# A change to a kernel

A Trainium2 kernel in raw Bass. Each change is traced through the code before it is run; then its result is given, and at the end why.

## The inputs

From the reference program:

~~~python
kernel_name = 'mk_vit_tower_cls_d4_tok_img768_r4_af86bf'
~~~

The reference program's inputs, by name, type and shape:

~~~text
x: float32 [64, 64, 64, 3]
cls_tok: float32 [1, 1, 192]
L0_tok_W: float32 [768, 192]
L0_tok_b: float32 [192]
L0_tok_pos_emb: float32 [16, 192]
L0_attn_qkv_w: float32 [576, 192]
L0_attn_qkv_b: float32 [576]
L0_attn_proj_w: float32 [192, 192]
L0_attn_proj_b: float32 [192]
L0_attn_q_norm_w: float32 [16]
L0_attn_k_norm_w: float32 [16]
L0_ffn_norm1_w: float32 [192]
L0_ffn_w_qkv: float32 [192, 1152]
L0_ffn_w_out: float32 [768, 192]
L0_ffn_norm2_w: float32 [192]
L0_ffn_w_router: float32 [192, 16]
L0_ffn_w_gate_up: float32 [16, 192, 768]
L0_ffn_w_down: float32 [16, 384, 192]
L1_attn_A_real: float32 [192, 64]
L1_attn_A_imag: float32 [192, 64]
L1_attn_B_mat: float32 [192, 64]
L1_attn_C_mat: float32 [192, 64]
L1_attn_log_delta: float32 [192]
L1_ffn_w1: float32 [768, 192]
L1_ffn_b1: float32 [768]
L1_ffn_alpha_w1: float32 [768]
L1_ffn_alpha_a1: float32 [192]
L1_ffn_w2: float32 [192, 768]
L1_ffn_b2: float32 [192]
L1_ffn_alpha_w2: float32 [192]
L1_ffn_alpha_a2: float32 [768]
L2_attn_qkv_w: float32 [576, 192]
L2_attn_qkv_b: float32 [576]
L2_attn_qkv_B: float32 [576, 192]
L2_attn_proj_w: float32 [192, 192]
L2_attn_proj_b: float32 [192]
L2_attn_proj_B: float32 [192, 192]
L2_ffn_moe0_W1: float32 [192, 768]
L2_ffn_moe0_b1: float32 [768]
L2_ffn_moe0_W2: float32 [768, 192]
L2_ffn_moe0_b2: float32 [192]
L2_ffn_A1_W: float32 [5, 192, 768]
L2_ffn_A1_b: float32 [5, 768]
L2_ffn_A2_W: float32 [5, 768, 192]
L2_ffn_A2_b: float32 [5, 192]
L2_ffn_G_W: float32 [6, 192, 2]
L2_ffn_mids: int32 [64]
L3_attn_sp_w: float32 [16, 192]
L3_attn_sp_b: float32 [16]
L3_attn_in_w: float32 [576, 192]
L3_attn_in_b: float32 [576]
L3_attn_out_w: float32 [192, 192]
L3_attn_out_b: float32 [192]
L3_attn_qw: float32 []
L3_ffn_Wg: float32 [192, 4]
L3_ffn_bg: float32 [4]
L3_ffn_W1: float32 [4, 192, 768]
L3_ffn_b1: float32 [4, 768]
L3_ffn_W2: float32 [4, 768, 192]
L3_ffn_b2: float32 [4, 192]
~~~

## The kernel

This version passes the check below. Parts that the changes do not touch are left out, as marked.

~~~python
from contextlib import ExitStack
import numpy as np
import concourse.bass as bass
from concourse import mybir
from concourse.alu_op_type import AluOpType as ALU
F32 = mybir.dt.float32
BF16 = mybir.dt.bfloat16
I32 = mybir.dt.int32
U32 = mybir.dt.uint32
ACT = mybir.ActivationFunctionType
AX_X = mybir.AxisListType.X
B = 64
NP = 16
N = NP + 1
T = B * N
D = 192
HD = 96
HN = 12
HW = 16
HH = HN // 2
NC = 4
IC = B // NC
CW = IC * N
GI = 8
GPC = IC // GI
NG = B // GI
GW = GI * N
SLOT = 32
# ... lines 29 to 46 left out
class Env:
# ... lines 48 to 59 left out
    def idle_products(self, n, bank, width=512):
        for _ in range(n):
            self.nc.tensor.matmul(self.ps[bank][:, 0:width], self.ident, self.con[:, 0:width], start=True, stop=True)
# ... lines 63 to 75 left out
def cols(env, name):
    a, n = COLS[name]
    return env.vec[:, a:a + n]
def chunk(ap3, c):
    return ap3[:, :, c * CW:(c + 1) * CW]
class Norm:
    def __init__(self, env, name, x, done, counts, var_banks=(1,) * NC, left=0):
        self.env, self.x, self.done, self.counts, self.var_banks = env, x, done, counts, list(var_banks)
# ... lines 84 to 92 left out
    def mean(self, pe, c):
# ... lines 94 to 101 left out
        nc, env = self.env.nc, self.env
# ... lines 103 to 105 left out
    def centre(self, dve, c):
        nc, env = self.env.nc, self.env
        dve.wait_ge(self.mean_ready, c + 1)
        nc.vector.tensor_tensor(chunk(self.x, c), chunk(env.h, c), env.ps[self.mean_bank][0:HD, None, 0:CW].broadcast_to([HD, 2, CW]),
                                ALU.subtract).then_inc(self.centred, 1)
    def square(self, act, c):
        nc, env = self.env.nc, self.env
        act.wait_ge(self.centred, c + 1)
        if c >= 2:
            act.wait_ge(self.var_ready, c - 1)
        nc.scalar.activation(env.sq[:, c % 2], chunk(self.x, c), ACT.Square).then_inc(self.squared, 1)
    def var(self, pe, c):
        nc, env = self.env.nc, self.env
# ... lines 119 to 126 left out
    def rstd(self, act, c):
        nc, env = self.env.nc, self.env
        act.wait_ge(self.var_ready, c + 1)
        if c >= 2:
            act.wait_ge(self.ready, c - 1)
        nc.scalar.activation(env.rs[:, c % 2], env.ps[self.var_banks[c]][0:HD, 0:CW], ACT.Ln, bias=env.ln_eps[0:HD, :]).then_inc(self.log_var, 1)
        act.wait_ge(self.log_var, c + 1)
        nc.scalar.activation(env.rs[:, c % 2], env.rs[:, c % 2], ACT.Exp, scale=-0.5).then_inc(self.rstd_ready, 1)
    def scale(self, dve, c):
        nc, env = self.env.nc, self.env
        dve.wait_ge(self.rstd_ready, c + 1)
        nc.vector.tensor_tensor(chunk(self.x, c), chunk(self.x, c), env.rs[:, c % 2, None, :].broadcast_to([HD, 2, CW]),
                                ALU.mult).then_inc(self.ready, 1)
    def overlapped(self, first, second, engine, start, stop=NC, begun=False):
# ... lines 141 to 146 left out
class Weights:
    def __init__(self, env, region, name, dram):
        self.env, self.region, self.name, self.dram = env, region, name, dram
        self.allocate()
    def sb(self, n, shape, dt=F32):
        return self.region.enter_context(self.env.nc.sbuf_tensor(f"{self.name}_{n}", shape, dt))
# ... lines 153 to 245 left out
class Response:
    def __init__(self, env, region, dram):
        nc = env.nc
        def sb(n, shape):
            return region.enter_context(nc.sbuf_tensor("response_" + n, shape, F32))
        self.env, self.prm_dram, self.steps = env, dram["prm"], 0
# ... lines 252 to 357 left out
    def sum_up(self, dve):
        dve.wait_ge(self.ready, 1)
        self.env.nc.vector.reduce_sum(self.env.taps[:], self.y[:], AX_X)
def stage_tokens(env, patches, w, pos, response, ahead=()):
    nc = env.nc
    with ExitStack() as ctx:
# ... lines 364 to 371 left out
        ln = Norm(env, "tok_ln", env.x, placed, [2 * (c + 1) for c in range(NC)], var_banks=(1, 2, 3, 1), left=1)
# ... lines 373 to 418 left out
        def _(dve):
# ... lines 420 to 425 left out
            for c in range(NC):
                for m in range(2):
                    dve.wait_ge(embedded, 2 * c + m + 1)
                    src = env.ps[2 * c + m][0:HD, 0:IC * NP].rearrange("p (i n) -> p i n", n=NP)
# ... lines 430 to 452 left out
def stage_narrow_attention(env, name, weights, rms=False, quantum=False, response=None, ahead=(), before=None, left=0, first_rms=None, router=None):
    nc = env.nc
    x, ps = env.x, env.ps
    HP = HN + 1 if quantum else HN
    with ExitStack() as ctx:
# ... lines 458 to 470 left out
        pt = sb("pt", [N * HH, 2, 4, 128])
# ... lines 472 to 474 left out
        ct = sb("ct", [128, 2, 2, D])
# ... lines 476 to 478 left out
        xt_ready, xt_taken = sem("xt_ready"), sem("xt_taken")
        qk_evicted, k_spread = sem("qk_evicted"), [sem("k0_spread"), sem("k1_spread")]
        vt_zero, v_padded, v_taken, v_written, v_in = sem("vt_zero"), sem("v_padded"), sem("v_taken"), sem("v_written"), [sem("v0_in"), sem("v1_in")]
        qk_ready = qk_evicted
        if rms:
            rsq = sb("rsq", [HD, 2, CW])
            rrs = sb("rrs", [HD, 2, CW])
            head_sq, head_ms, head_log, head_rstd, head_scaled = (
                sem(n) for n in ("head_squared", "head_ms", "head_log", "head_rstd", "head_scaled"))
            qk_ready = head_scaled
        if quantum:
# ... lines 490 to 496 left out
            gated_b = sb("gated_b", [HD, 2, 2])
            gated_mask = sb("gated_mask", [128, 4])
            tiny = sb("tiny", [128, 2])
            (s_proj, s_taken, s_squared, s_norm, s_factor, s_scaled, ov_squared, fid_ready, spread, qt_ready, qt_moved, gate_step) = (
                sem(n) for n in (
                    "s_proj", "s_taken", "s_squared", "s_norm", "s_factor", "s_scaled", "overlap_squared", "fidelity_ready",
# ... lines 503 to 508 stand in the diff
        ln = Norm(env, name + "_ln", x, added, [2 * (c + 1) for c in range(NC)], var_banks=(0,) * NC, left=left)
        L = NC - 1
        if first_rms is not None:
            first_rms.bank, first_rms.ready_src = ps[3], ln.ready
        carried = range(before.kept, NC) if before is not None else ()
# ... lines 514 to 516 left out
        NT = 4
        @block.sync
        def _(sp):
            def write_values(c):
                rows = v_rows[c, 0:2 * CW].rearrange("(a t) d -> t a d", a=2)
                for u in range(2):
                    sp.wait_ge(v_taken, 2 * c + 1)
                    sp.dma_start(rows[128 * u:128 * (u + 1)], vtok[:, c % 2, u * D:(u + 1) * D].rearrange("p (a d) -> p a d", a=2)).then_inc(v_written, 16)
                for a in range(2):
                    sp.wait_ge(v_taken, 2 * c + 2)
                    sp.dma_start(rows[256:CW, a], vtok[SLOT * (a + 1) - (CW - 256):SLOT * (a + 1), c % 2, 2 * D:2 * D + HD]).then_inc(v_written, 16)
            def read_values(c):
# ... lines 529 to 531 left out
                else:
                    sp.wait_ge(ctx_ready, GPC * (c - 1))
                for h in range(HH):
                    sp.dma_start(vt_rows[h::HH, c % 2, :, h * HW:(h + 1) * HW],
                                 bass.AP(v_rows.tensor, c * (2 * CW + 1) * HD + h * HW, [[HD, N + 1], [N * HD, 2 * IC], [1, HW]])).then_inc(v_in[c % 2], 16)
# ... lines 537 to 548 left out
        def _(pe):
# ... lines 550 to 558 left out
            def project_k(c):
                for m in range(2):
# ... lines 561 to 568 stand in the diff
                if c in carried:
                    pe.wait_ge(before.ready, c + 1)
# ... lines 571 to 579 stand in the diff
                        nc.tensor.matmul(v_bank[:, u * D:(u + 1) * D], tokens, wqkv[:, a, 2 * D:3 * D], start=a == 0, stop=a == 1)
                for a in range(2):
                    tokens = chunk(x, c)[:, a, CW - SLOT:CW]
                    for m in range(2):
                        last = nc.tensor.matmul(v_bank[SLOT * m:SLOT * (m + 1), 2 * D:2 * D + HD], tokens,
                                                wqkv[:, a, 2 * D + m * HD:2 * D + (m + 1) * HD], start=a == 0, stop=a == 1)
                last.then_inc(v_proj, 1)
            def states():
                for m in range(2):
                    for a in range(2):
                        for c in range(NC):
                            last = nc.tensor.matmul(ps[4 + m][SLOT * c:SLOT * (c + 1), 0:CW], wsp[:, a, m * SLOT:(m + 1) * SLOT],
                                                    chunk(x, c)[:, a], start=a == 0, stop=a == 1)
                    last.then_inc(s_proj, 1)
            def state_norms():
                pe.wait_ge(s_taken, 2)
                pe.wait_ge(s_squared, 1)
# ... lines 597 to 609 stand in the diff
                for a in range(2):
                    pe.wait_ge(k_spread[a], c + 1)
                if g >= 2:
                    pe.wait_ge(shifted, g - 1)
# ... lines 614 to 616 left out
                for i in range(GI):
                    i16 = (g % GPC) * GI + i
                    for a in range(2):
                        o = (i // 4) * HN * N + a * HH * N
                        last = nc.tensor.matmul(bank[SLOT * (i % 4):SLOT * (i % 4 + 1), o:o + HH * N],
# ... lines 622 to 628 stand in the diff
                    o = 2 * HN * N + (i // 4) * 2 * N
                    last = nc.tensor.matmul(bank[SLOT * (i % 4):SLOT * (i % 4 + 1), o:o + 2 * N],
                                            st[SLOT * c:SLOT * (c + 1), 0, i16 * N:i16 * N + SLOT], st[SLOT * c:SLOT * (c + 1), :, i16 * N:(i16 + 1) * N],
                                            start=True, stop=True)
                last.then_inc(scored, 1)
# ... lines 634 to 640 stand in the diff
                        last = nc.tensor.transpose(ps[6][0:4 * N, (2 * f + a) * HD:(2 * f + a + 1) * HD],
                                                   x[:, a, o:o + 4 * N], env.ident[0:HD, 0:HD])
# ... lines 643 to 656 stand in the diff
                c = g // GPC
# ... lines 658 to 671 stand in the diff
            def turn_fidelities(c):
                pe.wait_ge(spread, 2 * GPC * (c + 1))
                if c:
                    pe.wait_ge(ln.log_var, c)
                for g in range(GPC):
                    for f in range(2):
                        o = (2 * g + f) * 128
                        last = nc.tensor.transpose(ps[0][0:4 * N, o:o + QR],
                                                   px[0:QR, g, f].rearrange("p i k -> p (i k)"), env.ident[0:QR, 0:QR])
# ... lines 681 to 694 stand in the diff
                pe.wait_ge(ctx_evicted, 2 * GPC * (c + 1))
                for m in range(2):
# ... lines 697 to 705 left out
                    if quantum:
                        pe.wait_ge(qt_moved, c + 1)
                        pe.wait_ge(xt_taken, GPC * (c + 1))
                    for f in range(2 * GPC if quantum else 0):
                        last = nc.tensor.matmul(to[0:HD, f * 4 * N:(f + 1) * 4 * N], xt[:, f // 2, f % 2, m],
                                                qt[:, f // 2, f % 2].rearrange("p (i n) -> p i n", n=SLOT)[:, :, 0:N],
                                                start=False, stop=f == 2 * GPC - 1)
                    last.then_inc(o_proj, 1)
# ... lines 714 to 792 stand in the diff
                if router is None:
                    env.idle_products(1, 2)
                else:
                    pe.wait_ge(router.small_in, 48)
                    pe.wait_ge(ln.ready, L)
# ... lines 798 to 804 left out
        def _(act):
            pre = name
            def take(c, t):
# ... lines 808 to 810 left out
                if c >= 2:
                    if is_k:
                        act.wait_ge(k_spread[m], c - 1)
                    else:
                        act.wait_ge(scored, GPC * (c - 1))
                dst = (k if is_k else q)[:, c % 2, m, 0:CW]
                bias = cols(env, pre + ("_kb" if is_k else "_qb"))[0:HD, m:m + 1]
                nc.scalar.activation(dst, ps[2 + m][0:HD, 0:CW], ACT.Identity, bias=bias).then_inc(qk_evicted, 1)
                if rms:
                    act.wait_ge(qk_evicted, n + 1)
                    if n >= 2:
                        act.wait_ge(head_ms, n - 1)
                    nc.scalar.activation(rsq[:, n % 2], dst, ACT.Square).then_inc(head_sq, 1)
            def take_states():
                for m in range(2):
                    act.wait_ge(s_proj, m + 1)
                    nc.scalar.activation(st[:, m, 0:CW], ps[4 + m][:, 0:CW], ACT.Identity,
                                         bias=cols(env, name + ("_spb", "_spbx")[m])).then_inc(s_taken, 1)
                act.wait_ge(s_taken, 1)
                nc.scalar.activation(ssq[:], st[:, 0, 0:CW], ACT.Square).then_inc(s_squared, 1)
            def take_norms(n):
# ... lines 832 to 838 left out
            def square_overlaps(g):
# ... lines 840 to 842 left out
                nc.scalar.activation(osq[:, g % 2].rearrange("p f e k -> p (f e k)"), ps[4 + g % 2][:, 2 * HN * N:2 * HN * N + 4 * N],
                                     ACT.Square, scale=HW ** 0.25).then_inc(ov_squared, 1)
            def head_rms(t):
# ... lines 846 to 852 stand in the diff
                act.wait_ge(v_proj, c + 1)
                if c >= 2:
                    act.wait_ge(v_written, 64 * (c - 1))
                nc.scalar.activation(vtok[:, c % 2, 0:2 * D], v_bank[:, 0:2 * D], ACT.Copy).then_inc(v_taken, 1)
                nc.scalar.activation(vtok[0:64, c % 2, 2 * D:2 * D + HD], v_bank[0:64, 2 * D:2 * D + HD], ACT.Copy).then_inc(v_taken, 1)
            def take_inputs(g):
                act.wait_ge(xt_ready, g + 1)
                if g >= 2:
                    act.wait_ge(o_proj, 2 * (g // GPC))
                nc.scalar.activation(xt[:, g % 2].rearrange("p f a d -> p (f a d)"), ps[6][0:4 * N, 0:4 * HD],
                                     ACT.Copy).then_inc(xt_taken, 1)
            def exponent(g):
                act.wait_ge(shifted, g + 1)
                nc.scalar.activation(p[:, g % 2], p[:, g % 2], ACT.Exp, scale=HW ** -0.5).then_inc(expd, 1)
            def take_weights(g):
# ... lines 868 to 874 stand in the diff
                    act.wait_ge(o_proj, 2 * c)
                nc.scalar.activation(qt[:, :, :, 0:QR], ps[0][0:4 * N, :].rearrange("p (g f q) -> p g f q", g=GPC, f=2)[:, :, :, 0:QR],
                                     ACT.Copy).then_inc(qt_moved, 1)
            def take_context(g):
                c = g // GPC
                act.wait_ge(ct_turned, g + 1)
                if c >= 2:
                    act.wait_ge(o_proj, 2 * (c - 1))
# ... lines 883 to 889 stand in the diff
            if quantum:
                act.wait_ge(gate_in, 16)
                nc.scalar.activation(gate[:, 0:1], gate[:, 0:1], ACT.Exp, scale=-1.0).then_inc(gate_step, 1)
# ... lines 893 to 977 stand in the diff
        @block.gpsimd
# ... lines 979 to 989 left out
        def _(dve):
            V = nc.vector
            def head_scale(c, t):
                n, m = NT * c + t, t % 2
                dst = (k if t < 2 else q)[:, c % 2, m, 0:CW]
                dve.wait_ge(head_rstd, n + 1)
                wcol = cols(env, name + ("_kn" if t < 2 else "_qn"))[0:HD, 0:1]
                V.scalar_tensor_tensor(dst, dst, wcol, rrs[:, n % 2], ALU.mult, ALU.mult).then_inc(head_scaled, 1)
            def spread_keys(c, a):
                dve.wait_ge(qk_ready, NT * c + a + 1)
                if c >= 2:
                    dve.wait_ge(scored, GPC * (c - 1))
                V.tensor_tensor(kx[:, c % 2, a].rearrange("p i (k h) -> p i k h", h=HH),
                                k[:, c % 2, a].rearrange("p (i k) -> p i k", k=N)[:, :, :, None].broadcast_to([HD, IC, N, HH]),
                                env.head_mask[:, None, None, :].broadcast_to([HD, IC, N, HH]), ALU.mult).then_inc(k_spread[a], 1)
            def add(c):
                for m in range(2):
                    dve.wait_ge(o_proj, 2 * c + m + 1)
                    hc = chunk(env.h, c)[:, m]
                    V.scalar_tensor_tensor(hc, ps[1 - m][0:HD, 0:CW], ob[:, m:m + 1], hc,
                                           ALU.add, ALU.add).then_inc(added, 1)
            def shift(g):
# ... lines 1012 to 1028 left out
                V.tensor_tensor(pg, ps[4 + g % 2][:, 0:PC].rearrange("p (j k h) -> p j k h", j=4, h=HH),
                                mx[:, g % 2, 0:4 * HH].rearrange("p (j h) -> p j h", h=HH)[:, :, None, :].broadcast_to([128, 4, N, HH]),
                                ALU.subtract).then_inc(shifted, 1)
            def total(g):
                dve.wait_ge(expd, g + 1)
                V.reduce_sum(sm[:, g % 2, 0:4 * HH].rearrange("p (j h) -> p j h", h=HH),
                             p[:, g % 2, 0:PC].rearrange("p (j k h) -> p j h k", j=4, h=HH), AX_X).then_inc(summed, 1)
                if quantum:
                    V.reduce_sum(sm[:, g % 2, 4 * HH:], p[:, g % 2, PC:].rearrange("p (f k) -> p f k", k=N), AX_X).then_inc(summed, 1)
# ... lines 1038 to 1040 left out
                if quantum:
                    if g >= 2:
                        dve.wait_ge(qt_ready, g // GPC)
                    for f in range(2):
                        V.scalar_tensor_tensor(px[:, g % 2, f], p[:, g % 2, None, PC + f * N:PC + (f + 1) * N].broadcast_to([128, 4, N]),
                                               sm[:, g % 2, 4 * HH + f:4 * HH + f + 1], gated_mask[:, :, None].broadcast_to([128, 4, N]),
                                               ALU.mult, ALU.mult).then_inc(spread, 1)
            def scale_context(g):
                dve.wait_ge(ctx_ready, g + 1)
# ... lines 1050 to 1056 stand in the diff
                dve.wait_ge(s_factor, 4)
                V.tensor_tensor(st[:, 0, 0:CW], st[:, 0, 0:CW], srs[:], ALU.mult).then_inc(s_scaled, 1)
                dve.wait_ge(s_taken, 2)
                V.scalar_tensor_tensor(st[:, 1, 0:CW], st[:, 1, 0:CW], env.conj[:, 0:1], srs[:], ALU.mult, ALU.mult)\
                    .then_inc(s_scaled, 1)
            if quantum:
# ... lines 1063 to 1068 left out
                V.tensor_scalar(gate[:, 1:2], gate[:, 0:1], -1.0, 1.0, ALU.mult, ALU.add).then_inc(gate_step, 1)
                dve.wait_ge(gate_step, 4)
# ... lines 1071 to 1125 stand in the diff
                ln.scale(dve, L)
        return ln
class Rms:
    def __init__(self, env, name, src, dst, w, bank, ready_src=None, per_chunk=1, early=False):
        self.bank = env.ps[bank]
        new_sem = env.handed_sem if early else env.sem
        self.env, self.src, self.dst, self.w, self.ready_src, self.per_chunk = env, src, dst, w, ready_src, per_chunk
# ... lines 1133 to 1137 left out
    def square(self, act, c):
        nc, env = self.env.nc, self.env
        if self.ready_src is not None:
            act.wait_ge(self.ready_src, self.per_chunk * (c + 1))
        if c >= 2:
            act.wait_ge(self.mean_ready, c - 1)
        nc.scalar.activation(self.sq[:, c % 2], chunk(self.src, c), ACT.Square).then_inc(self.squared, 1)
    def mean(self, pe, c):
        nc, env = self.env.nc, self.env
# ... lines 1147 to 1152 left out
    def factor(self, act, c):
        nc, env = self.env.nc, self.env
# ... lines 1155 to 1160 left out
    def scale(self, dve, c):
        nc = self.env.nc
        dve.wait_ge(self.factor_ready, c + 1)
        for a in range(2):
            nc.vector.scalar_tensor_tensor(chunk(self.dst, c)[:, a], chunk(self.src, c)[:, a], self.w[0:HD, a:a + 1],
                                           self.rs[:, c % 2], ALU.mult, ALU.mult).then_inc(self.ready, 1)
def stage_wide_attention(env, name, weights, n1, before, router, ahead=()):
    nc = env.nc
    x, x2, ps = env.x, env.x2, env.ps
    JQ = QH // 2
    R = JQ * N
    KC = KVH * N
    KS = KVH * SLOT
    TQK = JQ + KVH
    NT = TQK + 2
    RB = 4
    with ExitStack() as ctx:
# ... lines 1178 to 1192 left out
        pt = sb("pt", [KS, 2, 2, GI, R])
# ... lines 1194 to 1196 left out
        L = NC - 1
        n1.bank, n1.ready_src = ps[0], before.ready
        before.mean_bank = before.var_banks[L] = 1
# ... lines 1200 to 1203 left out
        scored, masked, maxed, shifted, expd, summed, inverted, normed = (
# ... lines 1205 to 1217 left out
        def _(pe):
# ... lines 1219 to 1237 left out
            def scores(g):
# ... lines 1239 to 1261 left out
            def weigh(g, u):
# ... lines 1263 to 1278 left out
            def project_out(c, parts):
# ... lines 1280 to 1337 left out
        def _(act):
            def take(c, t):
# ... lines 1340 to 1353 left out
            def take_values(g):
                n = fill_of(g, 0)
                act.wait_ge(filled, n + 1)
                if g >= 2:
                    act.wait_ge(filled, fill_of(g - 2, 6) + 1)
                nc.scalar.activation(vt[:, g % 2].rearrange("p i d -> p (i d)"), ps[6 + n % 2][0:KS, 0:GI * WD], ACT.Copy).then_inc(moved, 1)
            def exponent(g):
                act.wait_ge(shifted, g + 1)
                nc.scalar.activation(s[:], s[:], ACT.Exp, scale=WD ** -0.5).then_inc(expd, 1)
# ... lines 1363 to 1435 left out
        def _(dve):
# ... lines 1437 to 1456 left out
            def shift(g):
# ... lines 1458 to 1519 left out
def stage_routed_ffn(env, name, router, experts, src, E, K, TL, norm_out, load_experts=False, out=None):
    nc = env.nc
    ps = env.ps
# ... lines 1523 to 1532 left out
    with ExitStack() as ctx:
# ... lines 1534 to 1541 left out
        before = sb("before", [RT, NR + 1, E])
# ... lines 1543 to 1556 left out
        if top2:
# ... lines 1558 to 1562 left out
            spare = xtok[:, 1].rearrange("p t d -> p (t d)")
# ... lines 1564 to 1585 left out
        ln = Norm(env, name + "_ln", env.x, added, [-(-(c + 1) * CW // RT) for c in range(NC)], var_banks=(1, 6, 7, 1), left=2 if norm_out else 0)
# ... lines 1587 to 1988 left out
            def add(t):
                dve.wait_ge(out_turned, t + 1)
                hc = env.h[:, :, t * RT:t * RT + rows(t)]
                V.tensor_tensor(hc, hc, ps[2 + t % 4][0:HD, 0:2 * RT].rearrange("p (a r) -> p a r", a=2)[:, :, 0:rows(t)], ALU.add)\
                    .then_inc(added, 1)
# ... lines 1994 to 2013 left out
def stage_convolution(env, name, quant, before, ahead=()):
    nc = env.nc
    x, ps = env.x, env.ps
# ... lines 2017 to 2020 left out
    with ExitStack() as ctx:
# ... lines 2022 to 2034 left out
        ln = Norm(env, name + "_ln", x, final, [2 * (c + 1) for c in range(NC)], var_banks=(1, 4, 5, 6))
# ... lines 2036 to 2043 left out
        def _(pe):
# ... lines 2045 to 2055 left out
            def turn_weights(n):
# ... lines 2057 to 2096 left out
        def _(act):
# ... lines 2098 to 2100 left out
            def take_weights(n):
                which, a, f0, count = turns[n]
                act.wait_ge(quant_step, n + 1)
                if which == 0:
                    nc.scalar.activation(q1[:, a, f0 * 128:(f0 + count) * 128], ps[2 + n % 2][0:HD, 0:count * 128], ACT.Copy).then_inc(turned, 1)
                else:
                    nc.scalar.activation(q2[:, f0:f0 + count].rearrange("p f d -> p (f d)"), ps[2 + n % 2][:, 0:count * D], ACT.Copy).then_inc(turned, 1)
# ... lines 2108 to 2149 left out
            def add(c):
                dve.wait_ge(conv_ready, c + 1)
                hc = chunk(env.h, c)[:, 0]
                V.tensor_tensor(hc, hc, ps[4 + c][0:HD, 0:CW], ALU.add).then_inc(final, 1)
                hl = env.h4[:, 1, c * IC:(c + 1) * IC, J1:]
                V.tensor_tensor(hl, hl, ps[4 + c][0:HD, CW:CW + LATE].rearrange("p (b n) -> p b n", b=IC), ALU.add).then_inc(final, 1)
# ... lines 2156 to 2205 left out
    x, ps = env.x, env.ps
# ... lines 2207 to 2221 left out
        ln = Norm(env, name + "_ln", x, added, [2 * (c + 1) for c in range(NC)], var_banks=(3, 6, 7, 3), left=1)
# ... lines 2223 to 2319 left out
            def add(c):
                dve.wait_ge(biased, 2 * (c + 1))
                for m in range(2):
                    dve.wait_ge(down_ready, 2 * c + m + 1)
                    hm = chunk(env.h, c)[:, m]
                    V.scalar_tensor_tensor(hm, ps[4 + m][0:HD, 0:CW], s2[:, m:m + 1], hm, ALU.mult, ALU.add).then_inc(added, 1)
# ... lines 2326 to 2344 left out
def stage_class_ffn(env, name, weights, before, ahead=()):
    nc = env.nc
    x, ps = env.x, env.ps
# ... lines 2348 to 2353 left out
    XW = NCLS * B
    with ExitStack() as ctx:
# ... lines 2356 to 2371 left out
        ln = Norm(env, name + "_ln", x, pair_added, [4] * NC, var_banks=(1, 4, 5, 6))
        L = NC - 1
        before.var_banks[L] = 1
# ... lines 2375 to 2455 left out
        def _(act):
# ... lines 2457 to 2469 left out
            for e, (member, pos) in enumerate(ups):
                w = B * len(range(NCLS)[pos])
                for f in range(NF):
                    act.wait_ge(up_ready, n + 1)
                    nc.scalar.activation(hx[:, member, f, pos], ps[2 + n % 2][:, 0:w].rearrange("p (n b) -> p n b", b=B), ACT.Gelu,
                                         bias=cols(env, f"{name}_eb1{e}")[:, f:f + 1]).then_inc(gelu_ready, 1)
# ... lines 2476 to 2548 left out
    head_mean = np.zeros((128, HD), np.float32)
    head_mean[:HD] = (f[:, None] // HW == f[None] // HW) / HW
    ident = np.eye(128, dtype=np.float32)
# ... lines 2552 to 2562 left out
    earlier = np.triu(np.ones((128, 128), np.float32), 1)
# ... lines 2564 to 2576 left out
    return [("earlier", earlier), ("valid", valid), ("lane_no", lane_no), ("tile_no", tile_no), ("row_no", row_no), ("slot_no", slot_no), ("expert_no", expert_no), ("same_tile", same_tile), ("same_expert", same_expert), ("ones", ones), ("image_mask", image_mask), ("conj", conj), ("slot_sum", slot_sum), ("cos", cos), ("sin", sin), ("causal", causal),
            ("mean_w", mean_w), ("head_mask", head_mask), ("head_mean", head_mean), ("ident", ident)]
# ... lines 2579 to 2581 left out
        env = Env(nc, ctx)
        env.h = env.sb("h", [HD, 2, T])
        env.h4 = env.h[:, :, :].rearrange("p a (b n) -> p a b n", n=N)
        env.x = env.sb("x", [HD, 2, T])
        env.x2 = env.sb("x2", [HD, 2, T])
        env.taps = env.sb("taps", [HD, 2, N])
        env.sq = env.sb("ln_sq", [HD, 2, 2, CW])
        env.rs = env.sb("ln_rs", [HD, 2, CW])
        env.ln_eps = env.sb("ln_eps", [128, 1])
        env.rms_eps = env.sb("rms_eps", [128, 1])
        env.vec = env.sb("vec", [128, d["vec"].shape[1]])
        env.vec_dram = d["vec"]
        env.vec_in = env.keep_sem("vec_in")
        env.con = env.sb("con", [128, con_n])
        env.con_dram = d["con"]
        env.con_in = env.keep_sem("con_in")
# ... lines 2598 to 2600 left out
        env.mean_w, env.head_mask, env.head_mean, env.ident = con("mean_w", HD), con("head_mask", HD), con("head_mean", HD), con("ident", 128)
        env.ones, env.image_mask, env.conj = con("ones", 128), con("image_mask", 128), con("conj", 128)
        env.slot_sum = con("slot_sum", 128)
        env.earlier, env.valid, env.tile_no = con("earlier", 128), con("valid", 128), con("tile_no", 128)
        env.row_no, env.slot_no, env.expert_no = con("row_no", 128), con("slot_no", 128), con("expert_no", 128)
        env.lane_no = con("lane_no", 128)
        env.same_tile, env.same_expert = con("same_tile", 128), con("same_expert", 128)
        env.x_rows = {"moe": nc.dram_tensor("moe_x_rows", (1 + T, D), F32).ap(),
                      "f3": nc.dram_tensor("f3_x_rows", (1 + T, 2 * D), F32).ap()}
        env.y_rows = nc.dram_tensor("y_rows", (MOE_TILES * 128 + 2 * T, D), F32).ap()
        env.row_zero = env.keep_sem("row_zero")
        env.cos, env.sin, env.causal = con("cos", 128), con("sin", 128), con("causal", QH // 2 * N)
        env.psall = ctx.enter_context(nc.psum_tensor("banks", [128, 8, 512], F32))
        env.ps = [env.psall[:, i, :] for i in range(8)]
# ... lines 2615 to 2677 left out
    for n, src in (("aa1", "alpha_a1"), ("aa2", "alpha_a2")):
# ... lines 2679 to 2691 left out
    more = [("s1_ld", halves(g["L1_attn_log_delta"])), ("f1_b1", tiles(g["L1_ffn_b1"])), ("f1_aw1", tiles(g["L1_ffn_alpha_w1"])),
            ("f1_b2", halves(g["L1_ffn_b2"])), ("f1_aw2", halves(g["L1_ffn_alpha_w2"])),
            ("f2_pb1", tiles(g["L2_ffn_moe0_b1"])), ("f2_pb2", halves(g["L2_ffn_moe0_b2"])),
            ("a3_spb", slots(g["L3_attn_sp_b"])), ("a3_spbx", slots(g["L3_attn_sp_b"][swap]))]
    for e in range(5):
        more += [(f"f2_eb1{e}", tiles(g["L2_ffn_A1_b"][e])), (f"f2_eb2{e}", halves(g["L2_ffn_A2_b"][e]))]
    for n, bias, out in (("a2", g["L2_attn_qkv_b"], g["L2_attn_proj_b"]), ("a3", g["L3_attn_in_b"], g["L3_attn_out_b"])):
# ... lines 2699 to 2724 left out
~~~

## The check

Each version is built for the chip and then run in the instruction-level simulator with its race detector on. The run must end, and the outputs must be finite and agree with the reference within bounds. A version can fail by a data race, a semaphore race, a deadlock, NaN or inf, wrong values, a read of memory that it has not written, or a refusal by the build. The simulator fills memory that was never written with NaN and refuses most reads of bytes that still belong to an earlier tile.

## Change 1, to the kernel above

~~~diff
--- before.py
+++ after.py
@@ -503,6 +503,13 @@
                     "q_spread", "qt_ready", "qt_moved", "gate_step"))
         scored = sem("scored")
         v_bank = ps[6]
+        G = GPC * NC
+        turn_bank = [ps[7]] * (G - 1) + [ps[4]]
+        ctx_bank = [ps[1]] * (G - 1) + [ps[2]]
+        ctx_turn_bank = [ps[7]] * (G - 1) + [ps[5]]
+        spare = 3 if quantum else 6
+        def head_bank(t):
+            return ps[6] if t >= 4 else ps[0] if t % 2 else ps[7]
         maxed, shifted, expd, summed, inverted = (sem(n) for n in ("maxed", "shifted", "expd", "summed", "inverted"))
         pt_ready, pt_evicted, ctx_ready, ct_scaled, ct_turned, ctx_evicted, added = (
             sem(n) for n in ("pt_ready", "pt_evicted", "ctx_ready", "ct_scaled", "ct_turned", "ctx_evicted", "added"))
@@ -561,8 +568,8 @@
                     if c >= 1:
                         pe.wait_ge(qk_evicted, NT * (c - 1) + 2 + m + 1)
                     project(c, 1, k_proj, m)
-            def project_q(c):
-                for m in range(2):
+            def project_q(c, halves=(0, 1)):
+                for m in halves:
                     pe.wait_ge(qk_evicted, NT * c + m + 1)
                     project(c, 0, q_proj, m)
             def values(c):
@@ -571,9 +578,9 @@
                 if c >= 1:
                     pe.wait_ge(v_taken, 2 * c)
                 if c >= 2 and quantum:
-                    pe.wait_ge(xt_taken, 2 * (c - 2) + 1)
+                    pe.wait_ge(xt_taken, 2 * (c - 1))
                 elif c >= 2 and rms:
-                    pe.wait_ge(head_log, NT * (c - 1) + 2)
+                    pe.wait_ge(head_log, NT * c)
                 for u in range(2):
                     for a in range(2):
                         tokens = chunk(x, c)[:, a, 128 * u:128 * (u + 1)]
@@ -597,13 +604,13 @@
                 nc.tensor.matmul(ps[5][:, 0:CW], env.slot_sum, ssq[:], start=True, stop=True).then_inc(s_norm, 1)
             def head_mean_square(t):
                 pe.wait_ge(head_sq, t + 1)
-                if t == 0:
-                    pe.wait_ge(v_taken, 4)
-                elif t % NT == 2 and NT < t < NT * (NC - 1):
-                    pe.wait_ge(v_taken, 2 * (t // NT + 2))
-                if t > 0:
+                if t >= NT and t % NT == 0:
+                    pe.wait_ge(v_taken, 2 * min(t // NT + 1, NC))
+                if t >= NT:
                     pe.wait_ge(head_log, t)
-                nc.tensor.matmul(ps[6][0:HD, 0:CW], env.head_mean, rsq[:, t % 2], start=True, stop=True).then_inc(head_ms, 1)
+                elif t >= 2:
+                    pe.wait_ge(head_log, t - 1)
+                nc.tensor.matmul(head_bank(t)[0:HD, 0:CW], env.head_mean, rsq[:, t % 2], start=True, stop=True).then_inc(head_ms, 1)
             def scores(g):
                 c = g // GPC
                 pe.wait_ge(qk_ready, NT * c + NT)
@@ -622,7 +629,7 @@
                                                 q[:, c % 2, a, i16 * N:i16 * N + SLOT], kx[:, c % 2, a, i16, :],
                                                 start=True, stop=True)
                 if quantum and g == 0:
-                    env.idle_products(2, 7)
+                    env.idle_products(1, 7)
                     pe.wait_ge(s_scaled, 2)
                 for i in range(GI if quantum else 0):
                     i16 = (g % GPC) * GI + i
@@ -634,7 +641,8 @@
             def turn_inputs(g):
                 if g >= 1:
                     pe.wait_ge(xt_taken, g)
-                pe.wait_ge(v_taken, 2 * min(g // 2 + 2 + g % 2, NC))
+                if g % 2 == 0:
+                    pe.wait_ge(v_taken, 2 * min(g // 2 + 2, NC))
                 for f in range(2):
                     for a in range(2):
                         o = (g * GI + 4 * f) * N
@@ -643,14 +651,16 @@
                 last.then_inc(xt_ready, 1)
             def turn_weights(g):
                 pe.wait_ge(expd, g + 1)
-                if g % 2:
+                if g == G - 1:
+                    pe.wait_ge(shifted, g)
+                elif g % 2:
                     pe.wait_ge(pt_evicted, g)
                 elif g:
                     pe.wait_ge(ctx_evicted, 2 * g)
                 for f in range(2):
                     for a in range(2):
                         j = 2 * f + a
-                        last = nc.tensor.transpose(ps[7][0:HH * N, j * 128:(j + 1) * 128],
+                        last = nc.tensor.transpose(turn_bank[g][0:HH * N, j * 128:(j + 1) * 128],
                                                    p[:, g % 2, j * HH * N:(j + 1) * HH * N], env.ident)
                 last.then_inc(pt_ready, 1)
             def weigh(g):
@@ -658,14 +668,16 @@
                 pe.wait_ge(pt_evicted, g + 1)
                 if g % GPC == 0:
                     pe.wait_ge(v_in[c % 2], 16 * HH * (c // 2 + 1))
-                if g >= 1:
+                if g == G - 1:
+                    pe.wait_ge(qk_evicted, NT * NC)
+                elif g >= 1:
                     pe.wait_ge(ct_scaled, g)
                 if g >= 1 and g % GPC == 0:
                     pe.wait_ge(added, 2 * (g // GPC - 1) + 1)
                 for i in range(GI):
                     for a in range(2):
                         o = (i // 4) * D + a * HD
-                        last = nc.tensor.matmul(ps[1][SLOT * (i % 4):SLOT * (i % 4 + 1), o:o + HD],
+                        last = nc.tensor.matmul(ctx_bank[g][SLOT * (i % 4):SLOT * (i % 4 + 1), o:o + HD],
                                                 pt[:, g % 2, 2 * (i // 4) + a, SLOT * (i % 4):SLOT * (i % 4 + 1)],
                                                 vt[:, c % 2, a, (g % GPC) * GI + i, :], start=True, stop=True)
                 last.then_inc(ctx_ready, 1)
@@ -681,14 +693,16 @@
                 last.then_inc(qt_ready, 1)
             def turn_context(g):
                 pe.wait_ge(ct_scaled, g + 1)
-                if g % GPC == 0:
-                    pe.wait_ge(pt_evicted, g + 2)
+                if g == G - 1:
+                    pe.wait_ge(shifted, G)
+                elif g % GPC == 0:
+                    pe.wait_ge(pt_evicted, g + (1 if g == G - GPC else 2))
                 else:
                     pe.wait_ge(ctx_evicted, 2 * g)
                 for f in range(2):
                     for a in range(2):
                         j = 2 * a + f
-                        last = nc.tensor.transpose(ps[7][0:HD, j * 128:(j + 1) * 128], ct[:, g % 2, f, a * HD:(a + 1) * HD], env.ident)
+                        last = nc.tensor.transpose(ctx_turn_bank[g][0:HD, j * 128:(j + 1) * 128], ct[:, g % 2, f, a * HD:(a + 1) * HD], env.ident)
                 last.then_inc(ct_turned, 1)
             def project_out(c):
                 pe.wait_ge(wo_in, 32 if quantum else 16)
@@ -714,79 +728,96 @@
             pe.wait_ge(w_in, 16)
             if quantum:
                 pe.wait_ge(wo_in, 32)
+            if quantum:
+                states()
             values(0)
             if quantum:
-                states()
+                state_norms()
             project_k(0)
-            values(1)
-            for c in carried:
-                before.mean(pe, c)
-            if quantum:
-                env.idle_products(1, 7)
-                state_norms()
-            project_q(0)
-            for c in carried:
-                before.var(pe, c)
+            project_q(0, (0,))
             if rms:
                 head_mean_square(0)
+            project_q(0, (1,))
+            if rms:
                 head_mean_square(1)
+            values(1)
             if rms:
                 head_mean_square(2)
+                env.idle_products(1, 4)
                 head_mean_square(3)
-            env.idle_products(5 if rms else 2 if before is None else 1, 7)
+                env.idle_products(2, 4)
+                for c in carried:
+                    before.mean(pe, c)
             scores(0)
-            if rms:
-                env.idle_products(1, 7)
+            if not rms:
+                for c in carried:
+                    before.mean(pe, c)
             scores(1)
-            for c in range(NC):
-                more = c + 1 < NC
-                if more:
-                    project_k(c + 1)
-                elif first_rms is not None:
-                    first_rms.mean(pe, 0)
-                else:
-                    env.idle_products(2, 2)
+            for c in range(NC - 1):
+                project_k(c + 1)
+                if c == 0:
+                    for b in carried:
+                        before.var(pe, b)
                 if quantum:
                     turn_inputs(2 * c)
                 turn_weights(2 * c)
-                if rms and more:
+                if rms:
                     head_mean_square(NT * (c + 1))
-                if more:
-                    project_q(c + 1)
-                elif first_rms is not None:
-                    first_rms.mean(pe, 1)
-                else:
-                    env.idle_products(2, 2)
+                project_q(c + 1)
                 weigh(2 * c)
-                if rms and more:
+                if rms:
                     head_mean_square(NT * (c + 1) + 1)
                 turn_weights(2 * c + 1)
                 if c >= 1:
                     ln.mean(pe, c - 1)
-                if c + 2 < NC:
+                else:
+                    env.idle_products(1, 0, 256)
+                if rms:
+                    head_mean_square(NT * (c + 1) + 2)
+                elif quantum:
+                    turn_inputs(2 * c + 1)
+                elif c + 2 < NC:
                     values(c + 2)
-                elif not more:
-                    env.idle_products(1, 2)
-                if rms and more:
-                    head_mean_square(NT * (c + 1) + 2)
-                if quantum:
-                    turn_inputs(2 * c + 1)
+                else:
+                    env.idle_products(2, 6)
                 turn_context(2 * c)
                 weigh(2 * c + 1)
-                if rms and more:
+                if rms:
                     head_mean_square(NT * (c + 1) + 3)
+                if rms or quantum:
+                    if c + 2 < NC:
+                        values(c + 2)
+                    elif first_rms is not None:
+                        first_rms.mean(pe, 0)
+                        env.idle_products(1, 6)
+                    else:
+                        env.idle_products(2, spare)
                 if c >= 1:
                     ln.var(pe, c - 1)
-                if more:
-                    scores(2 * c + 2)
+                scores(2 * c + 2)
                 turn_context(2 * c + 1)
                 if quantum:
                     turn_fidelities(c)
-                if more:
-                    scores(2 * c + 3)
-                else:
-                    env.idle_products(2, 2)
+                scores(2 * c + 3)
                 project_out(c)
+            if quantum:
+                turn_inputs(2 * L)
+            turn_weights(2 * L)
+            turn_weights(2 * L + 1)
+            ln.mean(pe, L - 1)
+            weigh(2 * L)
+            if quantum:
+                turn_inputs(2 * L + 1)
+            weigh(2 * L + 1)
+            if first_rms is not None:
+                first_rms.mean(pe, 1)
+            ln.var(pe, L - 1)
+            turn_context(2 * L)
+            turn_context(2 * L + 1)
+            if quantum:
+                turn_fidelities(L)
+            env.idle_products(1, spare)
+            project_out(L)
             if not left:
                 env.idle_products(1, 2)
                 ln.mean(pe, L)
@@ -846,7 +877,7 @@
                 act.wait_ge(head_ms, t + 1)
                 if t >= 2:
                     act.wait_ge(head_scaled, t - 1)
-                nc.scalar.activation(rrs[:, t % 2], ps[6][0:HD, 0:CW], ACT.Ln, bias=env.rms_eps[0:HD, :]).then_inc(head_log, 1)
+                nc.scalar.activation(rrs[:, t % 2], head_bank(t)[0:HD, 0:CW], ACT.Ln, bias=env.rms_eps[0:HD, :]).then_inc(head_log, 1)
                 act.wait_ge(head_log, t + 1)
                 nc.scalar.activation(rrs[:, t % 2], rrs[:, t % 2], ACT.Exp, scale=-0.5).then_inc(head_rstd, 1)
             def take_values(c):
@@ -868,7 +899,7 @@
                 act.wait_ge(pt_ready, g + 1)
                 if g >= 2:
                     act.wait_ge(ctx_ready, g - 1)
-                nc.scalar.activation(pt[:, g % 2].rearrange("p a b -> p (a b)"), ps[7][0:HH * N, 0:512], ACT.Copy).then_inc(pt_evicted, 1)
+                nc.scalar.activation(pt[:, g % 2].rearrange("p a b -> p (a b)"), turn_bank[g][0:HH * N, 0:512], ACT.Copy).then_inc(pt_evicted, 1)
             def take_fidelities(c):
                 act.wait_ge(qt_ready, c + 1)
                 if c >= 1:
@@ -883,7 +914,7 @@
                 for a in range(2):
                     o = (g % GPC) * GW
                     bias, scale = (gated_b[:, 0, a:a + 1], gate[0:HD, 1:2]) if quantum else (cols(env, pre + "_vb")[0:HD, a:a + 1], 1.0)
-                    src = ps[7][0:HD, 256 * a:256 * (a + 1)].rearrange("p (i s) -> p i s", s=SLOT)[:, :, 0:N]
+                    src = ctx_turn_bank[g][0:HD, 256 * a:256 * (a + 1)].rearrange("p (i s) -> p i s", s=SLOT)[:, :, 0:N]
                     nc.scalar.activation(cx[:, c % 2, a, o:o + GW].rearrange("p (i n) -> p i n", n=N), src, ACT.Identity,
                                          bias=bias, scale=scale).then_inc(ctx_evicted, 1)
             act.preload_act_table_set("natural_log_exp_and_others")
@@ -893,85 +924,97 @@
             act.wait_ge(pad_zero, 3 if quantum else 1)
             if quantum:
                 act.wait_ge(gate_step, 5)
+            if quantum:
+                take_states()
             take_values(0)
             if quantum:
-                take_states()
-            for t in range(2):
-                take(0, t)
-                if t == 0:
-                    take_values(1)
-                if quantum:
-                    take_norms(t)
+                take_norms(0)
+            take(0, 0)
+            if quantum:
+                take_norms(1)
+            take(0, 1)
+            if quantum:
+                take_norms(2)
             if rms:
-                before.square(act, L)
-                take(0, 2)
                 head_rms(0)
-                take(0, 3)
+            take(0, 2)
+            if quantum:
+                take_norms(3)
+            if rms:
                 head_rms(1)
-                before.rstd(act, L)
+            take(0, 3)
+            if rms:
                 head_rms(2)
                 head_rms(3)
-            else:
-                for c in carried:
-                    before.square(act, c)
-                for t in range(2, 4):
-                    take(0, t)
-                    if quantum:
-                        take_norms(t)
-                for c in carried:
-                    before.rstd(act, c)
+            take_values(1)
             if quantum:
                 square_overlaps(0)
             exponent(0)
+            for c in carried:
+                before.square(act, c)
             if quantum:
                 square_overlaps(1)
-            for c in range(NC):
-                more = c + 1 < NC
-                if more:
-                    take(c + 1, 0)
-                    take(c + 1, 1)
-                elif first_rms is not None:
-                    first_rms.square(act, 0)
-                    first_rms.square(act, 1)
+            for c in range(NC - 1):
+                take(c + 1, 0)
+                take(c + 1, 1)
+                if c == 0:
+                    for b in carried:
+                        before.rstd(act, b)
                 if quantum:
                     take_inputs(2 * c)
                 take_weights(2 * c)
-                if rms and more:
+                if rms:
                     head_rms(NT * (c + 1))
-                if not more and first_rms is not None:
-                    first_rms.factor(act, 0)
                 exponent(2 * c + 1)
-                if more:
-                    take(c + 1, 2)
-                if rms and more:
+                take(c + 1, 2)
+                if rms:
                     head_rms(NT * (c + 1) + 1)
-                if more:
-                    take(c + 1, 3)
+                take(c + 1, 3)
                 take_weights(2 * c + 1)
-                if not more and first_rms is not None:
-                    first_rms.factor(act, 1)
-                if c + 2 < NC:
+                if not rms and not quantum and c + 2 < NC:
                     take_values(c + 2)
+                if first_rms is not None and c == NC - 2:
+                    first_rms.square(act, 0)
                 if c >= 1:
                     ln.square(act, c - 1)
-                if rms and more:
+                if rms:
                     head_rms(NT * (c + 1) + 2)
                 if quantum:
                     take_inputs(2 * c + 1)
                 take_context(2 * c)
-                if rms and more:
+                if rms:
                     head_rms(NT * (c + 1) + 3)
+                if (rms or quantum) and c + 2 < NC:
+                    take_values(c + 2)
                 if c >= 1:
                     ln.rstd(act, c - 1)
-                if quantum and more:
+                if quantum:
                     square_overlaps(2 * c + 2)
                 take_context(2 * c + 1)
                 if quantum:
                     take_fidelities(c)
-                if more:
-                    exponent(2 * c + 2)
-                if quantum and more:
+                exponent(2 * c + 2)
+                if quantum:
                     square_overlaps(2 * c + 3)
+                if first_rms is not None and c == NC - 2:
+                    first_rms.factor(act, 0)
+            exponent(2 * L + 1)
+            if quantum:
+                take_inputs(2 * L)
+            take_weights(2 * L)
+            take_weights(2 * L + 1)
+            ln.square(act, L - 1)
+            if quantum:
+                take_inputs(2 * L + 1)
+            if first_rms is not None:
+                first_rms.square(act, 1)
+            take_context(2 * L)
+            take_context(2 * L + 1)
+            if quantum:
+                take_fidelities(L)
+            ln.rstd(act, L - 1)
+            if first_rms is not None:
+                first_rms.factor(act, 1)
             if not left:
                 ln.square(act, L)
                 ln.rstd(act, L)
@@ -1050,7 +1093,7 @@
                 if g >= 2:
                     dve.wait_ge(ct_turned, g - 1)
                 V.tensor_tensor(ct[:, g % 2].rearrange("p f (h d) -> p f h d", d=HW),
-                                ps[1][:, 0:2 * D].rearrange("p (f h d) -> p f h d", f=2, d=HW),
+                                ctx_bank[g][:, 0:2 * D].rearrange("p (f h d) -> p f h d", f=2, d=HW),
                                 sm[:, g % 2, 0:4 * HH].rearrange("p (f h) -> p f h", f=2)[:, :, :, None].broadcast_to([128, 2, HN, HW]),
                                 ALU.mult).then_inc(ct_scaled, 1)
             def scale_states():
@@ -1071,55 +1114,62 @@
                 V.tensor_scalar(gated_b[:, 1], cols(env, name + "_ob")[0:HD, :], gate[0:HD, 1:2], None, ALU.mult)
                 V.tensor_scalar(gated_b[:, 0], cols(env, name + "_vb")[0:HD, :], gate[0:HD, 1:2], None, ALU.mult).then_inc(gate_step, 1)
                 dve.wait_ge(gate_step, 5)
+            ob = gated_b[:, 1] if quantum else cols(env, name + "_ob")[0:HD, :]
+            if rms:
+                head_scale(0, 0)
+            spread_keys(0, 0)
+            if rms:
+                head_scale(0, 1)
+            spread_keys(0, 1)
+            if rms:
+                head_scale(0, 2)
+                head_scale(0, 3)
+            if quantum:
+                scale_states()
+            shift(0)
             for c in carried:
                 before.centre(dve, c)
-            if rms:
-                for t in range(2):
-                    head_scale(0, t)
-            spread_keys(0, 0)
-            spread_keys(0, 1)
-            if rms:
-                for t in range(2, 4):
-                    head_scale(0, t)
-            if quantum:
-                scale_states()
-            for c in carried:
-                before.scale(dve, c)
-            ob = gated_b[:, 1] if quantum else cols(env, name + "_ob")[0:HD, :]
-            shift(0)
-            for c in range(NC):
-                more = c + 1 < NC
+            for c in range(NC - 1):
                 shift(2 * c + 1)
                 if c >= 1:
                     add(c - 1)
-                if response is not None and c == NC - 1:
-                    response.sum_up(dve)
                 total(2 * c)
-                if more and not rms:
+                if not rms:
                     spread_keys(c + 1, 0)
                 total(2 * c + 1)
-                if rms and more:
+                if rms:
                     head_scale(c + 1, 0)
                 scale_context(2 * c)
-                if rms and more:
+                if c == 0:
+                    for b in carried:
+                        before.scale(dve, b)
+                if rms:
                     spread_keys(c + 1, 0)
                     head_scale(c + 1, 1)
-                if more:
-                    spread_keys(c + 1, 1)
-                if not more and first_rms is not None:
-                    first_rms.scale(dve, 0)
-                    first_rms.scale(dve, 1)
+                spread_keys(c + 1, 1)
                 if c >= 1:
                     ln.centre(dve, c - 1)
-                if rms and more:
+                if rms:
                     head_scale(c + 1, 2)
                 scale_context(2 * c + 1)
-                if rms and more:
+                if rms:
                     head_scale(c + 1, 3)
-                if more:
-                    shift(2 * c + 2)
+                shift(2 * c + 2)
                 if c >= 1:
                     ln.scale(dve, c - 1)
+            shift(2 * L + 1)
+            add(L - 1)
+            total(2 * L)
+            total(2 * L + 1)
+            ln.centre(dve, L - 1)
+            scale_context(2 * L)
+            scale_context(2 * L + 1)
+            if response is not None:
+                response.sum_up(dve)
+            ln.scale(dve, L - 1)
+            if first_rms is not None:
+                first_rms.scale(dve, 0)
+                first_rms.scale(dve, 1)
             add(L)
             if not left:
                 ln.centre(dve, L)
~~~

### Trace

**1. The hunks.**
- Setup: G = GPC*NC = 2*4 = 8. `turn_bank`, `ctx_bank` and `ctx_turn_bank` move group 7 to ps[4], ps[2] and ps[5]; `spare` is 3 or 6; `head_bank(t)` gives ps[7]/ps[0] for t < 4, then ps[6].
- `project_q` gains `halves`.
- `values`: the waits on `xt_taken` and `head_log` rise.
- `head_mean_square`: new bank and waits.
- `scores`: one idle product fewer.
- `turn_inputs`: `v_taken` is waited for on even g only.
- `turn_weights`, `weigh`, `turn_context`: last group gets its own bank and wait.
- PE order: prologue reordered, loop cut to NC-1 trips, tail for L = 3 unrolled.
- ACT: `head_rms`, `take_weights`, `take_context` read the new banks; order changed alike.
- DVE: `scale_context` reads `ctx_bank[g]`; order changed alike.

**2. Last-group banks.** `turn_weights(7)` writes ps[4] after `expd` >= 8 and `shifted` >= 7. Scores(6) lived in ps[4]; shift(6) is its DVE reader and gives `shifted` = 7. The ACT reader, `square_overlaps(6)`, is issued before exponent(7) on ACT, a strict FIFO by the Trainium skill's TensorE page, and exponent(7) gives `expd` = 8. `weigh(7)` writes ps[2] after `qk_evicted` >= 16, which is every take of four chunks. `turn_context(7)` writes ps[5] after `shifted` >= 8. `turn_context(6)` stays in ps[7] and waits for `pt_evicted` >= 7, the copy of group 6; group 7's transpose is no longer in ps[7]. These waits name the right readers.

**3. Head banks with rms.** t = 2 reuses ps[7] after `head_log` >= 1, and t = 3 reuses ps[0] after `head_log` >= 2: each is the Ln that read the earlier head. t = 4 uses ps[6] and waits for `v_taken` >= 2*min(2,4) = 4, so values(1) has been copied. values(2) waits for `head_log` >= 8, after heads 4 to 7; ACT runs `head_rms(7)` before `take_values(2)`, matching PE. t = 12 waits for `v_taken` >= 8, and values(3) precedes it. Closed by `pe.wait_ge(head_log, NT * c)`.

**4. Value bank with quantum.** values(2) waits for `xt_taken` >= 2*(2-1) = 2. PE has called `turn_inputs(0)` and `turn_inputs(1)` in trip 0, and ACT takes both in trip 0 before `take_values(2)`. In trip 1 `turn_inputs(2)` waits for `v_taken` >= 6, given by `take_values(2)` at the end of trip 0. Its odd partner waits only for `xt_taken`; no new values intervene between the two. Counts agree.

**5. Prologue with quantum.** PE: states, values(0), state_norms, project_k(0), project_q(0). ACT: take_states, take_values(0), take_norms interleaved with takes. `state_norms` waits for `s_taken` >= 2 and `s_squared` >= 1, both from `take_states`, which now comes first. DVE spreads keys, then runs `scale_states`, then shift(0); scores(0) waits for the spread keys and then for `s_scaled` >= 2. The orders agree on the printed lines.

**6. Does every fidelity turn still get its norm tick?** PE's `turn_fidelities(c)` begins with `pe.wait_ge(spread, 2 * GPC * (c + 1))` and `if c: pe.wait_ge(ln.log_var, c)`; it ends with `last.then_inc(qt_ready, 1)`. The tick comes from `Norm.rstd` on ACT: its Ln ends with `.then_inc(self.log_var, 1)`, once per call. ACT's consumer `take_fidelities(c)` begins with `act.wait_ge(qt_ready, c + 1)`.

Trip c = 0: no `log_var` wait; `qt_ready` reaches 1 and `take_fidelities(0)` passes.

Trip c = 1: PE needs `log_var` >= 1. ACT calls `ln.rstd(act, 0)` before `take_context(2)`, `take_context(3)` and `take_fidelities(1)`. It is met.

Trip c = 2: PE needs `log_var` >= 2. `ln.rstd(act, 1)` precedes `take_fidelities(2)`. It is met.

Tail, c = L = 3: PE runs `ln.var(pe, 2)`, `turn_context(6)`, `turn_context(7)`, then `turn_fidelities(3)`, which needs `log_var` >= 3. Only the third call, `ln.rstd(act, 2)`, can supply that.

ACT's tail is `take_context(2 * L)`, `take_context(2 * L + 1)`, `if quantum: take_fidelities(L)`, then `ln.rstd(act, L - 1)`. So `take_fidelities(3)` stands ahead of the third rstd, and it waits for `qt_ready` >= 4.

**7. Can anything break that ring?** `qt_ready` has had 3 ticks; the fourth is at the end of `turn_fidelities(3)`, still behind its own wait. `log_var` has had 2 ticks. The ACT stream executes its waits in order, so rstd(2) is not reached. In the removed loop, trip c = 3 placed `ln.rstd(act, c - 1)` ahead of `take_context(2 * c + 1)` and `take_fidelities(c)`, so the third tick came first; the new tail inverts that pair while the wait in `turn_fidelities` is unchanged. PE waits for ACT and ACT for PE.

Is the quantum path used? The stage call is left out, but the table holds `a3_spb` and `a3_spbx`, which only `take_states` of a quantum stage reads among the printed lines.

**8. The spare bank.** With quantum, `env.idle_products(1, spare)` in the tail writes ps[3], which is `first_rms.bank` when that is given. ACT's `first_rms.factor(act, 1)` is the last ACT reader and nothing printed between `first_rms.mean(pe, 1)` and the idle product waits for it. That would be a PSUM conflict if `first_rms` goes to the quantum stage, but the idle product stands after `turn_fidelities(3)` and so is never reached there.

**9. Carried norm.** `before.mean` and `before.var` now come later, after `scores` and `project_k(1)`. Their banks depend on lines left out (514 to 516), so no finding rests on them. On order: ACT squares after exponent(0), DVE centres after shift(0), and ACT's `before.rstd` follows take(1, 1), which project_k(1) feeds ahead of `before.var`. No ring there.

**10. Weighing.** Bank moves and head waits hold on the printed lines. The inversion of `take_fidelities(L)` and `ln.rstd(act, L - 1)` against `pe.wait_ge(ln.log_var, c)` stops the quantum stage on every schedule. The ps[3] conflict sits behind it. The expected first failure is that PE and ACT block each other at the end of the quantum attention stage.

Verdict before the run: it deadlocks (chance of passing: 4 in 100).

### Result

The version failed with a data race.

~~~text
PsumBankConflict: PSUM bank conflict (core 0): Activation READ(banks) and the earlier PE WRITE(banks) both use PSUM bank 6, partitions 0-31, and nothing orders them: the earlier instruction is PE instruction #403 and engine Activation is only synchronized with PE instructions through #400.
Prior Instruction I-937 :  PE Matmult out=[dt.float32@banks_set+3072:[[4096, 128], [1, 512]]] in=[dt.float32@con_set:[[1215, 128], [1, 512]], dt.float32@con_set+1087:[[1215, 128], [1, 128]]] start_tensor_calc=True stop_tensor_calc=True tile_size=(128, 128) tile_position=(0, 0) 
Current Instruction I-1320 : ACT Activation wait:S[a0_head_scaled]>=14 out=[dt.float32@a0_rrs_set+272:[[544, 96], [1, 272]]] in=[dt.float32@banks_set+3072:[[4096, 96], [1, 272]], dt.float32@rms_eps_set:[[1, 96], [1, 1]], 1, 0] func=ActivationFunctionType.Ln  update:S[a0_head_log]++1
~~~

## Trying a fix

PE's #403, a 512-wide idle product, writes bank 6 (3072 = 6*512). The Activation is `head_rms(15)`'s Ln: `head_scaled` >= 14 means t = 15. `head_bank(15)` is ps[6]. In trip c = 2 the change issues `head_mean_square(15)`, then `env.idle_products(1, 6)` or, without `first_rms`, `idle_products(2, spare)` with spare 6. Nothing waits for that Ln. A repair needs a bank whose reader is finished: bank 2, since `weigh(5)` waits for `pt_evicted` >= 6, after `take(3, 2)` on ACT. In the tail `ct_scaled` >= 8 frees bank 2, also avoiding `first_rms` in ps[3]. An added Ln wait would stall PE. Separately, step 6's ring between `turn_fidelities(3)` and `take_fidelities(3)` remains; the third `ln.rstd` must move ahead of the latter.

~~~diff
--- before.py
+++ after.py
@@ -508,5 +508,5 @@
         ctx_bank = [ps[1]] * (G - 1) + [ps[2]]
         ctx_turn_bank = [ps[7]] * (G - 1) + [ps[5]]
-        spare = 3 if quantum else 6
+        spare = 2
         def head_bank(t):
             return ps[6] if t >= 4 else ps[0] if t % 2 else ps[7]
@@ -790,5 +790,5 @@
                     elif first_rms is not None:
                         first_rms.mean(pe, 0)
-                        env.idle_products(1, 6)
+                        env.idle_products(1, spare)
                     else:
                         env.idle_products(2, spare)
@@ -1011,7 +1011,7 @@
             take_context(2 * L)
             take_context(2 * L + 1)
+            ln.rstd(act, L - 1)
             if quantum:
                 take_fidelities(L)
-            ln.rstd(act, L - 1)
             if first_rms is not None:
                 first_rms.factor(act, 1)
~~~

Bank 2 has no pending reader at either use, and `weigh(7)` writes it only after the trip's idle products. `ln.var(pe, 2)` precedes the tail's `turn_context` and `turn_fidelities` calls, so the earlier rstd gives `log_var` = 3 before `take_fidelities(3)` waits. Left-out norm bank assignments and later stages are the main risk: the race stopped the run in a0, so the other attention stages have not been checked under the new order. Chance of passing: 77 in 100.

The patched version passed the check.

The run confirms that the patched version passes the check; it was not run on a chip. The bank change cures the race without added waits and gives up only the choice of banks 6 and 3 for these fillers. No run tested alone either branch's filler, the tail's move to bank 2, or the `ln.rstd` move; which branch `a0` takes is not printed. Step 6's ring is read from the code, and no run showed it. That `first_rms` meets the tail filler is likewise open, since the stage calls are left out.

## Why change 1 failed

A 512-wide filler product with `start=True` replaces what its bank holds, so a filler may go only where the last reader is known to be finished. Before the change no filler followed head 15 in trip 2, and those of the last trip used bank 2.

A chip can be harmed: the Trainium skill's PSUM page says that a TensorE write and a ScalarE read in one bank and quadrant at the same time raise an error, and the read mostly gets wrong data. A filler that writes before the read replaces the mean squares.

The trace in hindsight. No step followed `env.idle_products(1, 6)` or `spare` = 6 after the last head product. Step 3 checked heads 4 and 12 and the values that follow heads, but not what follows head 15, where no values come. Step 10's "Bank moves and head waits hold on the printed lines" was therefore false. `head_bank` gives ps[6] for t >= 4, and the next printed PE write to it names no `head_log` wait; that would have shown it. Step 8 did ask this question of an idle product, but only of ps[3] in the tail.

Two smaller statements were false without changing the verdict. Step 6 put `ln.rstd(act, 0)` before `take_context(2)`; in trip 1 ACT runs `take_context(2 * c)` first and the rstd only after it, though still ahead of `take_context(3)` and `take_fidelities(1)`. Step 9 put `before.mean` after `scores`; with rms PE issues it before `scores(0)`.

The ring of steps 6 and 7 follows from the printed lines if the quantum stage runs, but no run shows it: the failing run stopped in `a0`. The patched version removes it by placing `ln.rstd(act, L - 1)` before `take_fidelities(L)`. It also moves step 8's tail filler to bank 2, which matters only if a quantum stage gets `first_rms`; that call is not printed.

To carry over. When filler products are moved or given a new bank, treat each as a write to its bank and find the last reader of that bank, particularly in the trip where the usual next writer, with its wait, drops out.
